# A change to a kernel

A Trainium2 kernel in raw Bass. Each change is traced through the code before it is run; then its result is given, and at the end why.

## The inputs

From the reference program:

~~~python
kernel_name = 'mk_decoder_preln_d1_seqx_r4_f0c10a'
~~~

The reference program's inputs, by name, type and shape:

~~~text
x: float32 [8, 256, 512]
ctx_2048: float32 [8, 256, 512]
mask_BxS2_if1: int32 [8, 256]
L0_attn_w_qkv: float32 [1536, 512]
L0_attn_w_swiglu: float32 [4096, 512]
L0_attn_w_out: float32 [512, 2048]
L0_xattn_w_q: float32 [512, 512]
L0_xattn_w_k: float32 [128, 512]
L0_xattn_w_v: float32 [128, 512]
L0_xattn_w_o: float32 [512, 512]
L0_xattn_b_o: float32 [512]
L0_ffn_gate_w: float32 [8, 512]
L0_ffn_w1: float32 [8, 256, 512]
L0_ffn_w2: float32 [8, 512, 256]
L0_ffn_w3: float32 [8, 256, 512]
L0_ffn_ws1: float32 [256, 512]
L0_ffn_ws2: float32 [512, 256]
L0_ffn_ws3: float32 [256, 512]
~~~

## The kernel

This version passes the check below. Parts that the changes do not touch are left out, as marked.

~~~python
from contextlib import ExitStack
import concourse.bass as bass
from concourse import mybir
from concourse.alu_op_type import AluOpType as ALU
ACT = mybir.ActivationFunctionType
AX = mybir.AxisListType
F32 = mybir.dt.float32
F32R = mybir.dt.float32r
U32 = mybir.dt.uint32
I32 = mybir.dt.int32
P = 128
D = 512
KB = D // P
BATCH, SEQ = 8, 256
TPB = SEQ // P
TILES = BATCH * TPB
DFF = 2048
GROUP = 256
JB = GROUP // P
MLP_GROUPS = DFF // GROUP
EXPERTS = 8
# ... lines 22 to 27 stand in the diff
UNITS = 3 * KVG
LN_EPS = 1e-5
RMS_EPS = 1.1920929e-07
MASKED = -1e37
SLOT_QKV, SLOT_MLP, SLOT_X = 0, 2, 2 + MLP_GROUPS
SLOT_O = SLOT_X + 1
SLOT_MOE = SLOT_X + 2
SLOTS = SLOT_MOE + 1 + EXPERTS
def after(eng, sem, value):
    if not (isinstance(value, int) and value <= 0):
        eng.wait_ge(sem, value)
# ... lines 39 to 42 left out
    if name[0] == "n":
        return "own" if name[1] == "0" else "out"
    return "out" if name[:2] in ("oT", "wo") else "in"
ORDER = list(PIECES.values())
PIECE_BANKS = 2
IN_BANK = [len(ORDER[k::PIECE_BANKS]) for k in range(PIECE_BANKS)]
# ... lines 49 to 54 stand in the diff
        return 4 * quad + r, range(4), 0
    j, part = divmod(r - 4, 2)
    return 4 * quad + j, range(2 * part, 2 * part + 2), 1
QUAD_ENDS = (3, 11, 15, 23)
def hold(eng, sem, value, settled):
    eng.wait_ge(sem, value)
    eng.sem_inc(settled, 1)
class Chain:
    def __init__(self, eng, sem, base=0, per=None, settled=None):
        self.eng, self.sem, self.base, self.n, self.per, self.settled = eng, sem, base, 0, per, settled
    def mark(self, ins):
        self.n += 1
        ins.then_inc(self.sem, 1)
        return self.n
    def wait(self, n):
        self.eng.wait_ge(self.sem, self.base + n)
        if self.settled is not None:
            self.eng.sem_inc(self.settled, 1)
    def link(self, ins):
        self.wait(self.mark(ins))
    def done(self):
        assert self.per is None or self.n == self.per, (self.n, self.per)
def decoder_layer(nc: bass.Bass, x, weights, ctx_t, mask, out):
    with ExitStack() as es:
        start = (nc.sbuf_base + 63) // 64 * 64
        place = [start]
        def at(name, shape, dt, off=None):
            size = 4
            for n in shape[1:]:
                size *= n
            if off is None:
                off = place[0]
                place[0] += (size + 31) // 32 * 32
            assert off + size <= nc.sbuf_usable_end, (name, off + size)
            return nc.alloc_sbuf_tensor_at(name, shape, dt, offset=off)
        acc = at("acc", [P, TILES, D], F32)
        feat_at = place[0]
        feat = at("feat", [P, 2, KB, BATCH * SEQ], F32R)
        wsplit = at("wsplit", [P, 2, 2, SLOT], F32R)
        raw0_at = place[0]
        wraw = at("wraw", [P, 2, SLOT], F32)
        raw1_at = raw0_at + 4 * SLOT
        ident = at("ident", [P, P], F32)
# ... lines 98 to 104 stand in the diff
        iota8 = at("iota8", [P, EXPERTS], F32)
        comb = at("comb", [P, TILES, EXPERTS], F32)
        stats = at("stats", [P, TPB, 6], F32)
        mv = at("mv", [P, TPB, 2], F32)
        ln = at("ln", [P, TPB, 8], F32)
        rq = at("rq", [P, 8], F32)
        sums = at("sums", [P, 4], F32)
# ... lines 112 to 126 stand in the diff
        sg = at("sg", [P, JB, CHUNK], F32)
        mlp_end = place[0]
        hd = at("hd", [P, TPC, D], F32)
        gl = at("gl", [P, 8, TPC, EXPERTS], F32)
        gs = at("gs", [P, 4, TPC], F32)
        gi = at("gi", [P, TPC, EXPERTS], U32)
        region(temp_at)
        q4 = at("q4", [P, HEADS, 4, HD], F32)
        v32 = at("v32", [P, 2, TPB, KVG, 2 * HD], F32)
# ... lines 136 to 159 left out
        assert place[0] <= feat_at + 65536
        ps = es.enter_context(nc.psum_tensor("ps", [P, 8, 512], F32))
        names = set()
        def sem(name):
            assert name not in names
            names.add(name)
            return es.enter_context(nc.semaphore(name))
        raw_loaded = [sem(f"raw_loaded{p}") for p in range(2)]
        w_ready = [sem(f"w_ready{p}") for p in range(2)]
        w_free = [sem(f"w_free{p}") for p in range(2)]
        pool_self = sem("pool_self")
# ... lines 171 to 181 stand in the diff
            "S", "mx", "P", "PT_ps", "O", "o_raw", "n_ps", "rden")}
        piece_read = [sem(f"c_piece_read{k}") for k in range(PIECE_BANKS)]
        PT_read = [sem(f"c_PT_read{k}") for k in range(2)]
        d = {n: sem("d_" + n) for n in (
            "iota", "stats", "rstd", "h", "hT_ps", "hT_hi", "hT", "dve", "pool", "logit", "copied", "shifted", "ex")}
        mlp = [{n: sem(f"mlp{i}_{n}") for n in ("up", "silu", "m", "hi", "lo", "down", "acc")} for i in range(2)]
        stored = sem("stored")
        block = es.enter_context(nc.Block())
        def slot_block(p, part, at_, n):
            return wsplit[:, p, part, at_:at_ + n]
        @block.sync
        def _(sp):
# ... lines 194 to 203 stand in the diff
            n = SLOT_X // 2
            for p in range(2):
                sp.wait_ge(w_ready[p], n)
                sp.dma_start(wraw[:, p, :], weights[2 * n + p]).then_inc(raw_loaded[p], 16)
            sp.wait_ge(w_ready[0], SLOT_X // 2 + 1)
            for b in range(BATCH):
                after(sp, c["ctx_s"], b)
                sp.dma_start(ctx_raw[:, :, :], ctx_t[b]).then_inc(c["ctx"], 16)
                after(sp, c["mask"], b)
                sp.dma_start(msk_i[:, :], mask[b:b + 1].broadcast_to([P, SEQ])).then_inc(c["mask_i"], 16)
            sp.wait_ge(c["ctx_s"], BATCH)
            sp.wait_ge(c["mask"], BATCH)
            k, n = piece_turn("k4T1", BATCH - 2)
            sp.wait_ge(piece_read[k], n + 1)
            sp.dma_start(wraw[:, 0, :], weights[SLOT_MOE]).then_inc(raw_loaded[0], 16)
            k, n = piece_turn("oT1", BATCH)
            sp.wait_ge(piece_read[k], n + 1)
            sp.dma_start(wraw[:, 1, :], weights[SLOT_MOE + 1]).then_inc(raw_loaded[1], 16)
# ... lines 222 to 228 left out
            for ch in range(CHUNKS):
                sp.wait_ge(mlp[1]["acc"], total - 4 * (CHUNKS - 1 - ch))
                t = slice(ch * TPC, (ch + 1) * TPC)
                sp.dma_start(out_v[:, t, :], acc[:, t, :]).then_inc(stored, 16)
            sp.wait_ge(stored, 16 * CHUNKS)
        @block.gpsimd
        def _(pool):
            nc.gpsimd.memset(half_neg[:, :], -0.5).then_inc(consts, 1)
            nc.gpsimd.memset(tri_f[:, :], 1.0).then_inc(pool_self, 1)
            nc.gpsimd.memset(ident[:, :], 0.0).then_inc(pool_self, 1)
            nc.gpsimd.memset(causal[:, :], 0.0).then_inc(pool_self, 1)
            pool.wait_ge(pool_self, 3)
            nc.gpsimd.affine_select(out=ident[:, :], in_=ident[:, :], compare_op=ALU.not_equal, fill=1.0,
                                    base=0, pattern=[[-1, P]], channel_multiplier=1).then_inc(consts, 1)
            nc.gpsimd.affine_select(out=tri_f[:, 0:P], in_=tri_f[:, 0:P], compare_op=ALU.is_ge, fill=0.0,
                                    base=0, pattern=[[1, P]], channel_multiplier=-1).then_inc(pool_self, 1)
            nc.gpsimd.affine_select(out=causal[:, P:SEQ], in_=causal[:, P:SEQ], compare_op=ALU.is_ge, fill=MASKED,
                                    base=0, pattern=[[-1, P]], channel_multiplier=1).then_inc(consts, 1)
            nc.gpsimd.iota(iota8[:, :], pattern=[[1, EXPERTS]], base=0, channel_multiplier=0,
# ... lines 248 to 319 stand in the diff
            PER_C = 4 + 2 + 2
            def ctx_split(b, ch):
                hold(pool, c["ctx"], 16 * b + 16, pool_held)
                if not isinstance(b, int) or b >= 1:
                    hold(pool, c["kv_ps"], b, pool_held)
                ch.link(nc.gpsimd.tensor_copy(ctx_s[:, 0, :, :], ctx_raw[:, :, :]))
                ch.link(nc.gpsimd.tensor_tensor(out=ctx_s[:, 1, :, :], in0=ctx_raw[:, :, :], in1=ctx_s[:, 0, :, :], op=ALU.subtract))
                pool.sem_inc(c["ctx_s"], 1)
            def batch_c(b, last):
                ch = Chain(pool, c["pool"], b * PER_C + 2, PER_C, pool_held)
                hold(pool, c["stats"], b + 1, pool_held)
# ... lines 331 to 333 left out
                pool.sem_inc(c["rstd"], 1)
# ... lines 335 to 360 left out
        def three(pe, out_, w_hi, w_lo, m_hi, m_lo, first, last):
            nc.tensor.matmul(out_, w_hi, m_hi, start=first, stop=False)
            nc.tensor.matmul(out_, w_lo, m_hi, start=False, stop=False)
            return nc.tensor.matmul(out_, w_hi, m_lo, start=False, stop=last)
        def mlp_pe(pe, s_, groups, slot0, input_ready):
# ... lines 366 to 368 left out
            def up(s, par, ch, first_of_group, wait_n, static0):
                if first_of_group:
                    pe.wait_ge(w_ready[par], wait_n)
                for j in range(JB):
# ... lines 373 to 376 left out
                    for kind in range(2):
                        for k in range(KB):
                            o = ((kind * JB + j) * KB + k) * P
                            mm = three(pe, ps[:, 2 * j + kind, :], slot_block(par, 0, o, P), slot_block(par, 1, o, P),
                                       feat[:, 0, k, ch * CHUNK:(ch + 1) * CHUNK], feat[:, 1, k, ch * CHUNK:(ch + 1) * CHUNK],
                                       k == 0, k == KB - 1)
                    mm.then_inc(s_["up"], 1)
            def down(s, par, ch, static0):
                sp_ = ch % 2
                pe.wait_ge(s_["lo"], JB * s + JB)
                for t in range(TPC):
                    if not static0:
                        pe.wait_ge(s_["acc"], TPC * s + t - 3)
                    for j in range(JB):
                        o = 2 * JB * KB * P + j * D
                        mm = three(pe, ps[:, 4 + t, :], m_s[:, sp_, 0, j, t * P:(t + 1) * P], m_s[:, sp_, 1, j, t * P:(t + 1) * P],
                                   slot_block(par, 0, o, D), slot_block(par, 1, o, D), j == 0, j == JB - 1)
                    mm.then_inc(s_["down"], 1)
                if ch == CHUNKS - 1:
                    pe.sem_inc(w_free[par], 1) if False else None
# ... lines 397 to 453 stand in the diff
                def pair(s, r, g_static, n_expr, parity, last):
                    pass
                par0 = slot0 % 2
                n0 = slot0 // 2
                def steps(s0, count, slot_half, par_first, last, ch0=0):
                    for g in range(count):
                        par = (par_first + g) % 2
                        for ch in range(ch0, CHUNKS):
                            s = s0 + (g * CHUNKS + ch - ch0)
                            final = last and g == count - 1 and ch == CHUNKS - 1
# ... lines 464 to 484 left out
            def piece(name, b, sides):
# ... lines 486 to 516 left out
                elif name[:3] == "q4T":
                    tt, r = int(name[3]), int(name[4])
                    pe.wait_ge(c["q4"], 2 * (b + 1) + tt + 1)
                    for i in range(4):
                        n = 4 * r + i
                        tr = nc.tensor.transpose(bank[:, i * P:(i + 1) * P], q4[:, 2 * n:2 * n + 2, :, :].rearrange("t h r d -> t (h r d)"),
                                                 ident[:, :])
                    tr.then_inc(c["q4T_ps"], 1)
                elif name[:1] == "q":
                    ready(f"hT{tt}")
                    for kb in range(KB):
                        mm = three(pe, bank, hTc[:, tt, 0, kb, :], hTc[:, tt, 1, kb, :],
                                   slot_block(0, 0, kb * D, D), slot_block(0, 1, kb * D, D), kb == 0, kb == KB - 1)
                    mm.then_inc(c["q_ps"], 1)
                elif name[0] == "n":
                    n = 4 * (b - int(name[1])) + 2 * int(name[1]) + tt
                    pe.wait_ge(c["o_raw"], n + 1)
                    for i in range(4):
                        tr = nc.tensor.transpose(bank[:, i * P:(i + 1) * P], o_raw[:, tt, i * P:(i + 1) * P], ident[:, :])
                    tr.then_inc(c["n_ps"], 1)
                elif name[:2] == "oT":
                    ready("n11")
                    for kb in range(KB):
                        tr = nc.tensor.transpose(bank[:, kb * P:(kb + 1) * P], o_tok[par(b, 1)][:, tt, kb * P:(kb + 1) * P], ident[:, :])
                    tr.then_inc(c["oT_ps"], 1)
# ... lines 542 to 549 stand in the diff
                    mm.then_inc(c["wo_ps"], 1)
            parity_now = [0]
            def par(b, back):
                return (parity_now[0] + back) % 2
            def scores(b, u):
                v, heads, tile = unit_of(u)
                after(pe, c["mx"], UNITS * b + u - 1)
                rows = slice(64 * (v % 2), 64 * (v % 2) + 64)
                w = P * (tile + 1)
                for n, i in enumerate(heads):
                    mm = nc.tensor.matmul(ps[:, u % 2, n * w:(n + 1) * w], q4T[rows, par(b, 0), 4 * (v // 2) + i, tile * P:(tile + 1) * P],
                                          k4T[rows, par(b, 0), v // 2, 0:w], start=True, stop=True)
                mm.then_inc(c["S"], 1)
            def probs_t(b, u):
                pe.wait_ge(c["P"], UNITS * b + u + 1)
                after(pe, PT_read[u % 2], UNITS // 2 * b + u // 2)
                for i in range(4):
                    tr = nc.tensor.transpose(ps[:, 2 + u % 2, i * P:(i + 1) * P], sc[:, u % 4, i * P:(i + 1) * P], ident[:, :])
# ... lines 568 to 649 left out
            pe.sem_inc(w_free[1], 1)
# ... lines 651 to 655 left out
        def mlp_act(act, s_):
            def act_step(s, ch, static0):
                for j in range(JB):
                    act.wait_ge(s_["up"], JB * s + j + 1)
                    nc.scalar.activation(sg[:, j, :], ps[:, 2 * j + 1, :], ACT.Silu).then_inc(s_["silu"], 1)
                    act.wait_ge(s_["m"], JB * s + j + 1)
                    if not (isinstance(s, int) and s < 2):
                        act.wait_ge(s_["down"], TPC * s - TPC)
                    nc.scalar.copy(m_s[:, ch % 2, 0, j, :], m_f[:, j, :]).then_inc(s_["hi"], 1)
# ... lines 665 to 708 stand in the diff
                step(s, s % CHUNKS, s == 0)
            with act.Fori(1, MLP_GROUPS // 2) as i:
                for r in range(2 * CHUNKS):
                    step(i * (2 * CHUNKS) + r, r % CHUNKS, False)
            def piece(name, b, pb):
                k, n = piece_turn(name, b)
                bank = ps[:, 6 + k, :]
                if name[:3] == "k4T":
                    t = int(name[3])
                    act.wait_ge(c["k4T_ps"], 2 * (b + 1) + t + 1)
                    nc.scalar.copy(k4T[:, pb, :, t * P:(t + 1) * P], bank.rearrange("p (k n) -> p k n", k=PAIRS)).then_inc(piece_read[k], 1)
                elif name[:3] == "q4T":
                    t, r = int(name[3]), int(name[4])
                    act.wait_ge(c["q4T_ps"], 8 * (b + 1) + 4 * t + r + 1)
                    nc.scalar.copy(q4T[:, pb, 4 * r:4 * r + 4, t * P:(t + 1) * P], bank.rearrange("p (k n) -> p k n", k=4)).then_inc(piece_read[k], 1)
            def exps(b, u):
# ... lines 725 to 727 left out
                for n in range(len(heads)):
                    cols = sc[:, u % 4, n * w:(n + 1) * w]
                    ins = nc.scalar.activation(cols, cols, ACT.Exp, bias=mxs[:, u % 4, n:n + 1], scale=-1.0)
# ... lines 731 to 783 left out
        def mlp_dve(dve, s_, scale_of):
# ... lines 785 to 789 left out
                nc.vector.tensor_tensor(m_s[:, ch % 2, 1, j, :], m_f[:, j, :], m_s[:, ch % 2, 0, j, :], ALU.subtract).then_inc(s_["lo"], 1)
# ... lines 791 to 793 left out
                    nc.vector.tensor_tensor(acc[:, tile, :], ps[:, 4 + t, :], acc[:, tile, :], ALU.add).then_inc(s_["acc"], 1)
# ... lines 795 to 801 left out
            def steps(s0, groups, last, expert, ch0=0):
                for g in range(groups):
                    for ch in range(ch0, CHUNKS):
# ... lines 805 to 807 left out
                        if not (isinstance(s, int) and s < CHUNKS):
                            dve.wait_ge(s_["acc"], TPC * s + TPC - TPC * CHUNKS)
                        for t in range(TPC):
                            tile = ch * TPC + t
                            scale = None
                            if expert is not None:
                                e = expert + g
                                scale = comb[:, tile, e:e + 1] if isinstance(e, int) else comb[:, tile, bass.ds(e, 1)]
                            sums_(s, t, tile, scale)
# ... lines 817 to 827 stand in the diff
                for t in range(TPB):
                    ch.mark(nc.vector.bn_stats(stats[:, t, :], accs(b, t)))
                hold(dve, ch.sem, ch.base + ch.n, dve_held)
                for t in range(TPB):
                    ins = nc.vector.bn_aggr(mv[:, t, :], stats[:, t, :])
# ... lines 833 to 889 stand in the diff
            with dve.Fori(1, MLP_GROUPS // 2 - 1) as i:
                steps(i * (2 * CHUNKS), 2, False, None)
            steps((MLP_GROUPS // 2 - 1) * 2 * CHUNKS, 2, True, None)
            dve.wait_ge(mlp[0]["acc"], TPC * CHUNKS * MLP_GROUPS)
# ... lines 894 to 900 stand in the diff
            def masks(b, pb):
                dve.wait_ge(c["mask_i"], 16 * b + 16)
                nc.vector.tensor_scalar(pad[:, :], msk_i[:, :], 0.0, MASKED, ALU.is_equal, ALU.mult).then_inc(c["pad"], 1)
                dve.wait_ge(c["pad"], b + 1)
                nc.vector.tensor_tensor(msk[:, pb, 0, :], pad[:, 0:P], causal[:, P:SEQ], ALU.add)
                nc.vector.tensor_tensor(msk[:, pb, 1:3, :].rearrange("p a n -> p (a n)"), pad[:, :],
                                        causal[:, :], ALU.add).then_inc(c["mask"], 1)
            def norm_c(b, t):
                nc.vector.bn_stats(stats[:, t, :], accs(b, t)).then_inc(c["dve"], 1)
                hold(dve, c["dve"], 4 * b + 2 * t + 1, dve_held)
                nc.vector.bn_aggr(mv[:, t, :], stats[:, t, :]).then_inc(c["dve"], 1)
                dve.wait_ge(c["dve"], 4 * b + 2 * t + 2)
                if t == TPB - 1:
                    dve.sem_inc(c["stats"], 1)
            def h_c(b, t):
                dve.wait_ge(c["rstd"], b + 1)
                after(dve, c["hT_ps"], 2 * b + t)
                nc.vector.tensor_scalar(hc[:, :], accs(b, t), mv[:, t, 0:1], ln[:, t, 0:1], ALU.subtract, ALU.mult).then_inc(c["h"], 1)
            def piece(name, b, pb):
                k, n = piece_turn(name, b)
                bank = ps[:, 6 + k, :]
# ... lines 922 to 938 left out
                    tile, which, i = (hTc, "hT", b + 1) if name[0] == "h" else (oT, "oT", b - 1)
# ... lines 940 to 1025 left out
                dve.sem_inc(d["stats"], 1)
# ... lines 1027 to 1071 left out
                    nc.vector.tensor_tensor(acc[:, tile, :], ps[:, 4 + t, :], acc[:, tile, :], ALU.add).then_inc(mlp[1]["acc"], 1)
# ... lines 1073 to 1084 left out
    cols = []
# ... lines 1086 to 1089 left out
    return np.concatenate(cols, axis=1)
# ... lines 1091 to 1095 left out
    qkv = f["L0_attn_w_qkv"]
# ... lines 1097 to 1126 left out
~~~

## The check

Each version is built for the chip and then run in the instruction-level simulator with its race detector on. The run must end, and the outputs must be finite and agree with the reference within bounds. A version can fail by a data race, a semaphore race, a deadlock, NaN or inf, wrong values, a read of memory that it has not written, or a refusal by the build. The simulator fills memory that was never written with NaN and refuses most reads of bytes that still belong to an earlier tile. The race detector takes semaphore waits and drains, with what follows from them, as order. Queue order serves between TensorE's matmuls and transposes, except in the row-tile case below; on another engine it does not order a compute instruction's write after an earlier compute instruction's read, whatever the distance. It also counts as data races, when nothing orders them, two engines on one PSUM bank and 32-partition quadrant, reads included; two matmuls from different row tiles of one tiling mode into one bank and quadrant; and two Pool instructions in which different Q7 cores both read or both write the same 16 partitions, the cores being counted from each operand's start partition. A wait on an engine's compute instruction covers its earlier compute instructions. Most reads of SBUF or PSUM bytes last written under another tensor's name are refused, padding included.

## Change 1, to the kernel above

~~~diff
--- before.py
+++ after.py
@@ -22,6 +22,7 @@
 CHUNK = 512
 CHUNKS = BATCH * SEQ // CHUNK
 TPC = CHUNK // P
+PIECE_A = 1024
 SLOT = (2 * JB * KB + JB * KB) * P
 HEADS, KVG, HD = 32, 8, 16
 PAIRS = KVG // 2
@@ -49,6 +50,8 @@
 def piece_turn(name, b):
     at = ORDER.index(name)
     return at % PIECE_BANKS, IN_BANK[at % PIECE_BANKS] * (b + 1) + at // PIECE_BANKS
+def place_a(b_parity, tt):
+    return b_parity if tt == 0 else 2
 def unit_of(u):
     quad, r = divmod(u, UNITS // 2)
     if r < 4:
@@ -98,7 +101,6 @@
         tri = at("tri", [P, 2 * P], F32R)
         causal = at("causal", [P, SEQ], F32)
         half_neg = at("half_neg", [P, 4], F32)
-        ones_row = at("ones_row", [1, P], F32R)
         stats_d = at("stats_d", [P, TPC, 6], F32)
         mv_d = at("mv_d", [P, TPC, 2], F32)
         ln_d = at("ln_d", [P, TPC, 2], F32)
@@ -112,15 +114,16 @@
         temp_at = place[0]
         def region(first):
             place[0] = first
-        ha = at("ha", [P, D], F32)
-        hTa = at("hTa", [P, 2, KB, P], F32R)
-        e_q = at("e_q", [P, TPB, D], F32)
-        w_k = at("w_k", [P, D], F32)
-        wv_f = at("wv_f", [P, D], F32)
-        wv_s = at("wv_s", [P, TPB, 2, 2, D], F32R)
+        hTa = at("hTa", [P, 2, 2, KB, P], F32R)
+        wv_s = at("wv_s", [P, 3, 2, 2, D], F32R)
         wce = at("wce", [P, 2 * SEQ], F32)
         tri_f = at("tri_f", [P, 2 * P], F32, off=place[0])
         den = at("den", [P, 2 * SEQ], F32)
+        region(raw1_at)
+        ha = at("ha", [P, D], F32)
+        e_q = at("e_q", [P, 3, D], F32)
+        w_k = at("w_k", [P, D], F32)
+        wv_f = at("wv_f", [P, D], F32)
         region(temp_at)
         m_s = at("m_s", [P, 2, 2, JB, CHUNK], F32R)
         m_f = at("m_f", [P, JB, CHUNK], F32)
@@ -171,11 +174,12 @@
         pool_held = sem("pool_held")
         dve_held = sem("dve_held")
         consts = sem("consts")
+        piece_loaded = [sem(f"a_piece_loaded{n}") for n in range(2 * SLOT // PIECE_A)]
         x_first = sem("x_first")
         x_rest = sem("x_rest")
         a = {n: sem("a_" + n) for n in (
             "stats", "rstd", "h", "acc", "hT_ps", "hT_hi", "hT", "q", "k", "v", "ssq", "rms", "e", "w",
-            "wv", "split", "pool", "dve", "scan", "wce", "den", "y", "yhi", "yT")}
+            "w_hi", "wv", "wv_hi", "split", "w_hi_piece", "w_piece", "w_sum", "rec", "pool", "dve", "scan", "wce", "den", "y", "yhi", "yT")}
         c = {n: sem("c_" + n) for n in (
             "ones", "ctx", "ctx_s", "mask_i", "pad", "mask", "dve", "pool", "stats", "rstd", "h", "hT_ps", "hT_hi",
             "kv_ps", "kv_hi", "k4T_ps", "q_ps", "q_hi", "q4", "q4T_ps", "oT_ps", "oT_hi", "wo_ps",
@@ -194,10 +198,16 @@
             x_v = x.rearrange("(t p) d -> p t d", p=P)
             out_v = out.rearrange("(t p) d -> p t d", p=P)
             sp.dma_start(acc[:, 0:TPB, :], x_v[:, 0:TPB, :]).then_inc(x_first, 16)
-            for s in range(2):
-                sp.dma_start(wraw[:, s, :], weights[s]).then_inc(raw_loaded[s], 16)
+            for n in range(2 * SLOT // PIECE_A):
+                s, at_ = divmod(n * PIECE_A, SLOT)
+                sp.dma_start(wraw[:, s, at_:at_ + PIECE_A], weights[s, :, at_:at_ + PIECE_A]).then_inc(piece_loaded[n], 16)
             sp.dma_start(acc[:, TPB:TILES, :], x_v[:, TPB:TILES, :]).then_inc(x_rest, 16)
-            with sp.Fori(1, SLOT_X // 2) as n:
+            sp.wait_ge(a["w_piece"], SLOT // PIECE_A)
+            sp.dma_start(wraw[:, 0, :], weights[2]).then_inc(raw_loaded[0], 16)
+            sp.wait_ge(a["split"], TILES)
+            sp.wait_ge(a["scan"], 2 * BATCH)
+            sp.dma_start(wraw[:, 1, :], weights[3]).then_inc(raw_loaded[1], 16)
+            with sp.Fori(2, SLOT_X // 2) as n:
                 for p in range(2):
                     sp.wait_ge(w_ready[p], n)
                     sp.dma_start(wraw[:, p, :], weights[bass.ds(2 * n + p, 1)].rearrange("s p n -> (s p) n")).then_inc(raw_loaded[p], 16)
@@ -248,72 +258,78 @@
                            allow_small_or_imprecise_dtypes=True).then_inc(d["iota"], 1)
             pool.wait_ge(pool_self, 4)
             nc.gpsimd.tensor_copy(tri[:, :], tri_f[:, :]).then_inc(consts, 1)
-            nc.gpsimd.tensor_copy(ones_row[:, :], tri_f[0:1, P:2 * P]).then_inc(consts, 1)
             split_count = [0]
             split_self = sem("split_self")
             def split(p, n, base):
-                hold(pool, raw_loaded[p], 16 * n + 16, pool_held)
+                hold(pool, raw_loaded[p], 16 * n, pool_held)
                 if not isinstance(n, int) or n >= 1:
                     hold(pool, w_free[p], n, pool_held)
                 nc.gpsimd.tensor_copy(wsplit[:, p, 0, :], wraw[:, p, :]).then_inc(split_self, 1)
                 hold(pool, split_self, base + 1, pool_held)
                 nc.gpsimd.tensor_tensor(out=wsplit[:, p, 1, :], in0=wraw[:, p, :], in1=wsplit[:, p, 0, :],
                                         op=ALU.subtract).then_inc(w_ready[p], 1)
-            split(1, 0, 0)
-            PER_A = 2 * 11
+            NORM_OPS, RMS_OPS = 10, 5
+            PER_A = NORM_OPS + TPB * RMS_OPS
             def rstd_a(b, ch):
                 hold(pool, a["stats"], b + 1, pool_held)
-                for t in range(TPB):
-                    m, v = mv[:, t, 0:1], mv[:, t, 1:2]
-                    L = [ln[:, t, i:i + 1] for i in range(8)]
-                    ch.link(nc.gpsimd.tensor_scalar(L[4], v, 1.0, LN_EPS, ALU.mult, ALU.add))
-                    ch.link(nc.gpsimd.tensor_tensor(out=L[0], in0=L[4], in1=half_neg[:, 0:1], op=ALU.pow))
-                    ch.link(nc.gpsimd.tensor_tensor(out=L[5], in0=v, in1=L[0], op=ALU.mult))
-                    ch.link(nc.gpsimd.tensor_tensor(out=L[5], in0=L[5], in1=L[0], op=ALU.mult))
-                    ch.link(nc.gpsimd.tensor_scalar(L[5], L[5], 1.0, RMS_EPS, ALU.mult, ALU.add))
-                    ch.link(nc.gpsimd.tensor_tensor(out=L[6], in0=L[5], in1=half_neg[:, 0:1], op=ALU.pow))
-                    ch.link(nc.gpsimd.tensor_tensor(out=L[1], in0=L[6], in1=L[0], op=ALU.mult))
-                    ch.link(nc.gpsimd.tensor_scalar(L[2], L[0], 1.0, 1.0, ALU.mult, ALU.add))
-                    ch.link(nc.gpsimd.tensor_tensor(out=L[7], in0=m, in1=L[0], op=ALU.mult))
-                    ch.link(nc.gpsimd.tensor_scalar(L[3], L[7], -1.0, 0.0, ALU.mult, ALU.add))
-                    ins = nc.gpsimd.tensor_scalar(L[4], L[3], 1.0, 0.0, ALU.mult, ALU.add)
-                    ch.mark(ins)
+                m, v = mv[:, :, 0:1], mv[:, :, 1:2]
+                L = [ln[:, :, i:i + 1] for i in range(8)]
+                minus_half = half_neg[:, 0:TPB].rearrange("p (t o) -> p t o", o=1)
+                def scaled(out_, in_, mul, add):
+                    ch.mark(nc.gpsimd.tensor_scalar(out_, in_, mul, add, ALU.mult, ALU.add))
+                def both(out_, in0, in1, op):
+                    ch.mark(nc.gpsimd.tensor_tensor(out=out_, in0=in0, in1=in1, op=op))
+                scaled(L[4], v, 1.0, LN_EPS)
+                ch.wait(ch.n)
+                both(L[0], L[4], minus_half, ALU.pow)
+                ch.wait(ch.n)
+                both(L[5], v, L[0], ALU.mult)
+                both(L[7], m, L[0], ALU.mult)
+                scaled(L[2], L[0], 1.0, 1.0)
+                ch.wait(ch.n)
+                both(L[5], L[5], L[0], ALU.mult)
+                scaled(L[3], L[7], -1.0, 0.0)
+                ch.wait(ch.n)
+                scaled(L[5], L[5], 1.0, RMS_EPS)
+                ch.wait(ch.n)
+                both(L[6], L[5], minus_half, ALU.pow)
+                ch.wait(ch.n)
+                both(L[1], L[6], L[0], ALU.mult)
                 ch.wait(ch.n)
                 pool.sem_inc(a["rstd"], 1)
-            PER_T = 14
-            def rms_and_split(b, tt, ch):
-                t = 2 * b + tt
-                for i in range(2):
-                    hold(pool, a["ssq"], 2 * t + i + 1, pool_held)
-                    ch.link(nc.gpsimd.tensor_scalar(rq[:, 2 + i:3 + i], sums[:, i:i + 1], 1.0 / D, RMS_EPS, ALU.mult, ALU.add))
-                    ch.link(nc.gpsimd.tensor_tensor(out=rq[:, 4 + i:5 + i], in0=rq[:, 2 + i:3 + i], in1=half_neg[:, 0:1], op=ALU.pow))
-                    ch.link(nc.gpsimd.tensor_scalar(rq[:, i:i + 1], rq[:, 4 + i:5 + i], [-1.0, 1.0][i], 0.0, ALU.mult, ALU.add))
-                    pool.sem_inc(a["rms"], 1)
-                if not isinstance(b, int) or b >= 1:
-                    hold(pool, a["scan"], 2 * b, pool_held)
-                hold(pool, a["w"], t + 1, pool_held)
-                ch.link(nc.gpsimd.tensor_copy(wv_s[:, tt, 0, 0, :], w_k[:, :]))
-                ch.link(nc.gpsimd.tensor_tensor(out=wv_s[:, tt, 0, 1, :], in0=w_k[:, :], in1=wv_s[:, tt, 0, 0, :], op=ALU.subtract))
-                hold(pool, a["wv"], t + 1, pool_held)
-                ch.link(nc.gpsimd.tensor_copy(wv_s[:, tt, 1, 0, :], wv_f[:, :]))
-                ch.link(nc.gpsimd.tensor_tensor(out=wv_s[:, tt, 1, 1, :], in0=wv_f[:, :], in1=wv_s[:, tt, 1, 0, :], op=ALU.subtract))
-                pool.sem_inc(a["split"], 1)
-            def batch_a(b, last):
-                per = PER_A + 2 * 10
-                ch = Chain(pool, a["pool"], b * per + PER_A, None, pool_held)
+            def rms(t, i, ch):
+                hold(pool, a["ssq"], 2 * t + i + 1, pool_held)
+                ch.link(nc.gpsimd.tensor_scalar(rq[:, 2 + i:3 + i], sums[:, i:i + 1], 1.0 / D, RMS_EPS, ALU.mult, ALU.add))
+                ch.link(nc.gpsimd.tensor_tensor(out=rq[:, i + 4 * (1 - i):i + 4 * (1 - i) + 1], in0=rq[:, 2 + i:3 + i], in1=half_neg[:, 0:1], op=ALU.pow))
+                if i == 0:
+                    ch.link(nc.gpsimd.tensor_scalar(rq[:, 0:1], rq[:, 4:5], -1.0, 0.0, ALU.mult, ALU.add))
+                pool.sem_inc(a["rms"], 1)
+            def batch_a(b, pb, last):
+                ch = Chain(pool, a["pool"], b * PER_A + NORM_OPS, None, pool_held)
                 for tt in range(TPB):
-                    rms_and_split(b, tt, ch)
+                    t = 2 * b + tt
+                    rms(t, 0, ch)
+                    if tt == 0 and not last:
+                        rstd_a(b + 1, ch)
+                    rms(t, 1, ch)
+                    at_ = place_a(pb, tt)
+                    hold(pool, a["w_hi"], t + 1, pool_held)
+                    nc.gpsimd.tensor_tensor(out=wv_s[:, at_, 0, 1, :], in0=w_k[:, :], in1=wv_s[:, at_, 0, 0, :], op=ALU.subtract)
+                    hold(pool, a["wv_hi"], t + 1, pool_held)
+                    nc.gpsimd.tensor_tensor(out=wv_s[:, at_, 1, 1, :], in0=wv_f[:, :], in1=wv_s[:, at_, 1, 0, :],
+                                            op=ALU.subtract).then_inc(a["split"], 1)
                 if not last:
-                    rstd_a(b + 1, ch)
-                    assert ch.n == per, ch.n
-            rstd_a(0, Chain(pool, a["pool"], 0))
-            with pool.Fori(0, BATCH - 1) as b:
-                batch_a(b, False)
-            batch_a(BATCH - 1, True)
+                    assert ch.n == PER_A, ch.n
+            rstd_a(0, Chain(pool, a["pool"], 0, None, pool_held))
+            batch_a(0, 0, False)
+            with pool.Fori(0, BATCH // 2 - 1) as i:
+                for r in range(2):
+                    batch_a(2 * i + (1 + r), (1 + r) % 2, False)
+            batch_a(BATCH - 1, (BATCH - 1) % 2, True)
             with pool.Fori(0, SLOT_X // 2 - 1) as n:
-                split(0, n + 1, 2 * n + 1)
-                split(1, n + 1, 2 * n + 2)
-            base = 1 + 2 * (SLOT_X // 2 - 1)
+                split(0, n + 1, 2 * n)
+                split(1, n + 1, 2 * n + 1)
+            base = 2 * (SLOT_X // 2 - 1)
             split(0, SLOT_X // 2, base)
             split(1, SLOT_X // 2, base + 1)
             base += 2
@@ -397,57 +413,73 @@
             return up, down
         @block.tensor
         def _(pe):
-            pe.wait_ge(consts, 5)
-            def qkv(b, tt):
+            pe.wait_ge(consts, 4)
+            def transposes(b, tt):
+                pe.wait_ge(a["h"], 2 * b + tt + 1)
+                for k in range(KB):
+                    tr = nc.tensor.transpose(ps[:, 7 * tt, k * P:(k + 1) * P], ha[:, k * P:(k + 1) * P], ident[:, :])
+                tr.then_inc(a["hT_ps"], 1)
+            def project(b, tt, i):
                 t = 2 * b + tt
-                hb = 0 if tt == 0 else 7
-                pe.wait_ge(a["h"], t + 1)
+                name, freed = (("q", "e"), ("k", "w_hi"), ("v", "wv"))[i]
+                if i == 0:
+                    pe.wait_ge(a["hT"], t + 1)
+                after(pe, a[freed], t)
                 for k in range(KB):
-                    tr = nc.tensor.transpose(ps[:, hb, k * P:(k + 1) * P], ha[:, k * P:(k + 1) * P], ident[:, :])
-                tr.then_inc(a["hT_ps"], 1)
-                pe.wait_ge(a["hT"], t + 1)
-                for i, (name, freed) in enumerate((("q", "e"), ("k", "w"), ("v", "wv"))):
-                    if not isinstance(b, int) or b + tt >= 1:
-                        pe.wait_ge(a[freed], t)
-                    for k in range(KB):
-                        col = (i * KB + k) * D
-                        p, o = col // SLOT, col % SLOT
-                        mm = three(pe, ps[:, 1 + i, :], hTa[:, 0, k, :], hTa[:, 1, k, :],
-                                   slot_block(p, 0, o, D), slot_block(p, 1, o, D), k == 0, k == KB - 1)
-                    mm.then_inc(a[name], 1)
-            def scan(b, half):
+                    col = (i * KB + k) * D
+                    p, o = col // SLOT, col % SLOT
+                    if isinstance(b, int) and t == 0:
+                        pe.wait_ge(a["w_piece"], col // PIECE_A + 1)
+                    mm = three(pe, ps[:, 1 + i, :], hTa[:, tt, 0, k, :], hTa[:, tt, 1, k, :],
+                               slot_block(p, 0, o, D), slot_block(p, 1, o, D), k == 0, k == KB - 1)
+                mm.then_inc(a[name], 1)
+            def scan(b, pb, half):
                 s = 2 * b + half
                 if half == 0:
                     pe.wait_ge(a["split"], 2 * b + 2)
-                if not (isinstance(b, int) and b == 0 and half == 0):
-                    pe.wait_ge(a["y"], s)
-                for bank, kind in ((4, 1), (5, 0)):
+                    pe.wait_ge(a["e"], 2 * b + 2)
+                after(pe, a["y"], s)
+                at0, at1 = place_a(pb, 0), place_a(pb, 1)
+                for bank, kind in ((5, 0), (4, 1)):
                     for i in range(2):
                         blk = slice((2 * half + i) * P, (2 * half + i + 1) * P)
                         o = ps[:, bank, i * SEQ:(i + 1) * SEQ]
-                        nc.tensor.matmul(o, wv_s[:, 0, kind, 0, blk], tri[:, :], start=True, stop=False)
-                        nc.tensor.matmul(o, wv_s[:, 0, kind, 1, blk], tri[:, :], start=False, stop=False)
+                        nc.tensor.matmul(o, wv_s[:, at0, kind, 0, blk], tri[:, :], start=True, stop=False)
+                        nc.tensor.matmul(o, wv_s[:, at0, kind, 1, blk], tri[:, :], start=False, stop=False)
                         o1 = ps[:, bank, i * SEQ + P:(i + 1) * SEQ]
-                        nc.tensor.matmul(o1, wv_s[:, 1, kind, 0, blk], tri[:, 0:P], start=False, stop=False)
-                        nc.tensor.matmul(o1, wv_s[:, 1, kind, 1, blk], tri[:, 0:P], start=False, stop=True)
+                        nc.tensor.matmul(o1, wv_s[:, at1, kind, 0, blk], tri[:, 0:P], start=False, stop=False)
+                        mm = nc.tensor.matmul(o1, wv_s[:, at1, kind, 1, blk], tri[:, 0:P], start=False, stop=True)
+                    if kind == 0:
+                        mm.then_inc(a["w_sum"], 1)
                 for i in range(2):
                     blk = slice((2 * half + i) * P, (2 * half + i + 1) * P)
                     for tt in range(TPB):
-                        tr = nc.tensor.transpose(ps[:, 6, i * SEQ + tt * P:i * SEQ + (tt + 1) * P], e_q[:, tt, blk], ident[:, :])
+                        tr = nc.tensor.transpose(ps[:, 6, i * SEQ + tt * P:i * SEQ + (tt + 1) * P], e_q[:, place_a(pb, tt), blk], ident[:, :])
                 tr.then_inc(a["scan"], 1)
-            pe.wait_ge(w_ready[0], 1)
-            pe.wait_ge(w_ready[1], 1)
-            qkv(0, 0)
-            qkv(0, 1)
-            with pe.Fori(0, BATCH - 1) as b:
-                scan(b, 0)
-                scan(b, 1)
-                qkv(b + 1, 0)
-                qkv(b + 1, 1)
+            def batch_a(b, pb, first, last):
+                project(b, 0, 0)
+                project(b, 0, 1)
+                transposes(b, 1)
+                if not first:
+                    scan(b - 1, 1 - pb, 0)
+                project(b, 0, 2)
+                project(b, 1, 0)
+                if not last:
+                    transposes(b + 1, 0)
+                if not first:
+                    scan(b - 1, 1 - pb, 1)
+                project(b, 1, 1)
+                project(b, 1, 2)
+            transposes(0, 0)
+            batch_a(0, 0, True, False)
+            with pe.Fori(0, BATCH // 2 - 1) as i:
+                for r in range(2):
+                    batch_a(2 * i + (1 + r), (1 + r) % 2, False, False)
+            batch_a(BATCH - 1, (BATCH - 1) % 2, False, True)
             pe.sem_inc(w_free[0], 1)
             pe.sem_inc(w_free[1], 1)
-            scan(BATCH - 1, 0)
-            scan(BATCH - 1, 1)
+            for half in range(2):
+                scan(BATCH - 1, (BATCH - 1) % 2, half)
             def run_mlp(s_, groups, slot0, before_up):
                 up, down = mlp_pe(pe, s_, groups, slot0, None)
                 last_group = groups - 1
@@ -542,8 +574,8 @@
                 else:
                     ready(f"oT{tt}")
                     bo = KB * (D + EXPERTS)
-                    nc.tensor.matmul(bank, ones_row[:, :], wsplit[0:1, 1, 0, bo:bo + D], start=True, stop=False)
-                    nc.tensor.matmul(bank, ones_row[:, :], wsplit[0:1, 1, 1, bo:bo + D], start=False, stop=False)
+                    nc.tensor.matmul(bank, tri[0:1, P:2 * P], wsplit[0:1, 1, 0, bo:bo + D], start=True, stop=False)
+                    nc.tensor.matmul(bank, tri[0:1, P:2 * P], wsplit[0:1, 1, 1, bo:bo + D], start=False, stop=False)
                     for kb in range(KB):
                         mm = three(pe, bank, oT[:, tt, 0, kb, :], oT[:, tt, 1, kb, :],
                                    slot_block(1, 0, kb * D, D), slot_block(1, 1, kb * D, D), False, kb == KB - 1)
@@ -665,44 +697,72 @@
             return act_step
         @block.scalar
         def _(act):
-            def tile_a(b, tt):
+            def hT_hi(b, tt):
                 t = 2 * b + tt
-                hb = 0 if tt == 0 else 7
                 act.wait_ge(a["hT_ps"], t + 1)
-                if not isinstance(b, int) or b + tt >= 1:
-                    act.wait_ge(a["v"], t)
-                nc.scalar.copy(hTa[:, 0, :, :], ps[:, hb, :]).then_inc(a["hT_hi"], 1)
-                act.wait_ge(a["q"], t + 1)
-                if (not isinstance(b, int)) or b >= 1:
-                    act.wait_ge(a["scan"], 2 * b)
-                nc.scalar.activation(e_q[:, tt, :], ps[:, 1, :], ACT.Square, accum_out=sums[:, 0:1]).then_inc(a["ssq"], 1)
+                after(act, a["v"], t - 1)
+                nc.scalar.copy(hTa[:, tt, 0, :, :], ps[:, 7 * tt, :]).then_inc(a["hT_hi"], 1)
+            def squares(b, pb, tt, i, out_):
+                t = 2 * b + tt
+                act.wait_ge(a[("q", "k")[i]], t + 1)
+                nc.scalar.activation(out_, ps[:, 1 + i, :], ACT.Square, accum_out=sums[:, i:i + 1]).then_inc(a["ssq"], 1)
+            def exp_q(b, pb, tt):
+                t = 2 * b + tt
+                after(act, a["scan"], 2 * b - 2 if tt == 0 else 2 * b)
+                squares(b, pb, tt, 0, e_q[:, place_a(pb, tt), :])
                 act.wait_ge(a["rms"], 2 * t + 1)
-                nc.scalar.activation(e_q[:, tt, :], ps[:, 1, :], ACT.Exp, scale=rq[:, 0:1]).then_inc(a["e"], 1)
-                act.wait_ge(a["k"], t + 1)
-                if not isinstance(b, int) or b + tt >= 1:
-                    act.wait_ge(a["split"], t)
-                nc.scalar.activation(w_k[:, :], ps[:, 2, :], ACT.Square, accum_out=sums[:, 1:2]).then_inc(a["ssq"], 1)
+                nc.scalar.activation(e_q[:, place_a(pb, tt), :], ps[:, 1, :], ACT.Exp, scale=rq[:, 0:1]).then_inc(a["e"], 1)
+            def exp_k(b, pb, tt, between=None):
+                t = 2 * b + tt
+                after(act, a["split"], t)
+                squares(b, pb, tt, 1, w_k[:, :])
+                if between:
+                    between()
                 act.wait_ge(a["rms"], 2 * t + 2)
                 nc.scalar.activation(w_k[:, :], ps[:, 2, :], ACT.Exp, scale=rq[:, 1:2]).then_inc(a["w"], 1)
-            def scan_a(b, half):
+                act.wait_ge(a["w"], t + 1)
+                nc.scalar.activation(wv_s[:, place_a(pb, tt), 0, 0, :], w_k[:, :], ACT.Copy).then_inc(a["w_hi"], 1)
+            def wv_hi(b, pb, tt):
+                act.wait_ge(a["wv"], 2 * b + tt + 1)
+                nc.scalar.copy(wv_s[:, place_a(pb, tt), 1, 0, :], wv_f[:, :]).then_inc(a["wv_hi"], 1)
+            def w_cum(b, half):
                 s = 2 * b + half
-                act.wait_ge(a["scan"], s + 1)
-                if not (isinstance(b, int) and b == 0 and half == 0):
-                    act.wait_ge(a["den"], s)
+                act.wait_ge(a["w_sum"], s + 1)
+                after(act, a["den"], s)
                 nc.scalar.activation(wce[:, :], ps[:, 5, :], ACT.Copy, bias=1e-6).then_inc(a["wce"], 1)
-                act.wait_ge(a["y"], s + 1)
-                dst = feat[:, 0, 2 * half:2 * half + 2, bass.ds(b * SEQ, SEQ)] if not isinstance(b, int) else \
-                    feat[:, 0, 2 * half:2 * half + 2, b * SEQ:(b + 1) * SEQ]
-                nc.scalar.copy(dst, den[:, :].rearrange("p (k n) -> p k n", k=2)).then_inc(a["yhi"], 1)
-            tile_a(0, 0)
-            tile_a(0, 1)
-            with act.Fori(0, BATCH - 1) as b:
-                scan_a(b, 0)
-                scan_a(b, 1)
-                tile_a(b + 1, 0)
-                tile_a(b + 1, 1)
-            scan_a(BATCH - 1, 0)
-            scan_a(BATCH - 1, 1)
+            def y_hi(b, half):
+                act.wait_ge(a["y"], 2 * b + half + 1)
+                cols = slice(b * SEQ, (b + 1) * SEQ) if isinstance(b, int) else bass.ds(b * SEQ, SEQ)
+                nc.scalar.copy(feat[:, 0, 2 * half:2 * half + 2, cols], den[:, :].rearrange("p (k n) -> p k n", k=2)).then_inc(a["yhi"], 1)
+            def batch_a(b, pb, first, last):
+                exp_q(b, pb, 0)
+                hT_hi(b, 1)
+                exp_k(b, pb, 0, None if first else lambda: w_cum(b - 1, 0))
+                if not first:
+                    y_hi(b - 1, 0)
+                wv_hi(b, pb, 0)
+                if not last:
+                    hT_hi(b + 1, 0)
+                exp_q(b, pb, 1)
+                if not first:
+                    w_cum(b - 1, 1)
+                exp_k(b, pb, 1)
+                if not first:
+                    y_hi(b - 1, 1)
+                wv_hi(b, pb, 1)
+            hT_hi(0, 0)
+            for n in range(2 * SLOT // PIECE_A):
+                s, at_ = divmod(n * PIECE_A, SLOT)
+                act.wait_ge(piece_loaded[n], 16)
+                nc.scalar.copy(wsplit[:, s, 0, at_:at_ + PIECE_A], wraw[:, s, at_:at_ + PIECE_A]).then_inc(a["w_hi_piece"], 1)
+            batch_a(0, 0, True, False)
+            with act.Fori(0, BATCH // 2 - 1) as i:
+                for r in range(2):
+                    batch_a(2 * i + (1 + r), (1 + r) % 2, False, False)
+            batch_a(BATCH - 1, (BATCH - 1) % 2, False, True)
+            for half in range(2):
+                w_cum(BATCH - 1, half)
+                y_hi(BATCH - 1, half)
             act.wait_ge(a["yT"], 2 * BATCH)
             step = mlp_act(act, mlp[0])
             for s in range(2 * CHUNKS):
@@ -817,11 +877,6 @@
             return head, steps
         @block.vector
         def _(dve):
-            dve.wait_ge(raw_loaded[0], 16)
-            ch0 = Chain(dve, a["dve"], 0)
-            ch0.link(nc.vector.tensor_copy(wsplit[:, 0, 0, :], wraw[:, 0, :]))
-            nc.vector.tensor_tensor(wsplit[:, 0, 1, :], wraw[:, 0, :], wsplit[:, 0, 0, :], ALU.subtract).then_inc(w_ready[0], 1)
-            DVE0 = 1
             def accs(b, tt):
                 return acc[:, 2 * b + tt, :] if isinstance(b, int) else acc[:, bass.ds(2 * b + tt, 1), :].rearrange("p o d -> p (o d)")
             def norm_stats(b, s_, ch):
@@ -833,57 +888,85 @@
                     ch.mark(ins)
                 ch.wait(ch.n)
                 dve.sem_inc(s_, 1)
-            def norm_a(b, ch):
-                norm_stats(b, a["stats"], ch)
+            def h_a(b, tt):
+                after(dve, a["hT_ps"], 2 * b + tt)
                 dve.wait_ge(a["rstd"], b + 1)
-            def tile_a(b, tt, ch):
+                nc.vector.tensor_scalar(ha[:, :], accs(b, tt), mv[:, tt, 0:1], ln[:, tt, 1:2], ALU.subtract, ALU.mult).then_inc(a["h"], 1)
+            def residual_a(b):
+                dve.wait_ge(a["h"], 2 * b + TPB)
+                for tt in range(TPB):
+                    nc.vector.tensor_scalar(accs(b, tt), accs(b, tt), ln[:, tt, 2:3], ln[:, tt, 3:4], ALU.mult, ALU.add).then_inc(a["acc"], 1)
+            def hT_lo(b, tt):
+                dve.wait_ge(a["hT_hi"], 2 * b + tt + 1)
+                hi, lo = (hTa[:, tt, part, :, :].rearrange("p k n -> p (k n)") for part in range(2))
+                nc.vector.tensor_tensor(lo, ps[:, 7 * tt, :], hi, ALU.subtract).then_inc(a["hT"], 1)
+            def w_times_v(b, tt):
                 t = 2 * b + tt
-                first = isinstance(b, int) and b + tt == 0
-                if not first:
-                    dve.wait_ge(a["hT_ps"], t)
-                nc.vector.tensor_scalar(ha[:, :], accs(b, tt), mv[:, tt, 0:1], ln[:, tt, 1:2], ALU.subtract, ALU.mult).then_inc(a["h"], 1)
-                dve.wait_ge(a["h"], t + 1)
-                nc.vector.tensor_scalar(accs(b, tt), accs(b, tt), ln[:, tt, 2:3], ln[:, tt, 3:4], ALU.mult, ALU.add).then_inc(a["acc"], 1)
-                hb = 0 if tt == 0 else 7
-                dve.wait_ge(a["hT_hi"], t + 1)
-                nc.vector.tensor_tensor(hTa[:, 1, :, :].rearrange("p k n -> p (k n)"), ps[:, hb, :],
-                                        hTa[:, 0, :, :].rearrange("p k n -> p (k n)"), ALU.subtract).then_inc(a["hT"], 1)
                 dve.wait_ge(a["v"], t + 1)
                 dve.wait_ge(a["w"], t + 1)
-                if not first:
-                    dve.wait_ge(a["split"], t)
+                after(dve, a["split"], t)
                 nc.vector.tensor_tensor(wv_f[:, :], ps[:, 3, :], w_k[:, :], ALU.mult).then_inc(a["wv"], 1)
-            def scan_a(b, half):
+            def y_a(b, half):
                 s = 2 * b + half
+                dve.wait_ge(a["scan"], s + 1)
                 dve.wait_ge(a["wce"], s + 1)
-                if not (isinstance(b, int) and b == 0 and half == 0):
-                    dve.wait_ge(a["yT"], s)
+                after(dve, a["yT"], s)
                 nc.vector.scalar_tensor_tensor(out=den[:, :], in0=ps[:, 6, :], scalar=1.0, in1=wce[:, :], op0=ALU.add,
                                                op1=ALU.mult).then_inc(a["den"], 1)
                 dve.wait_ge(a["den"], s + 1)
-                nc.vector.reciprocal(den[:, :], den[:, :]).then_inc(rec_done, 1)
-                dve.wait_ge(rec_done, s + 1)
+                nc.vector.reciprocal(den[:, :], den[:, :]).then_inc(a["rec"], 1)
+                dve.wait_ge(a["rec"], s + 1)
                 nc.vector.tensor_tensor(den[:, :], ps[:, 4, :], den[:, :], ALU.mult).then_inc(a["y"], 1)
-                dve.wait_ge(a["yhi"], s + 1)
+            def y_lo(b, half):
+                dve.wait_ge(a["yhi"], 2 * b + half + 1)
                 cols = slice(b * SEQ, (b + 1) * SEQ) if isinstance(b, int) else bass.ds(b * SEQ, SEQ)
                 nc.vector.tensor_tensor(feat[:, 1, 2 * half:2 * half + 2, cols], den[:, :].rearrange("p (k n) -> p k n", k=2),
                                         feat[:, 0, 2 * half:2 * half + 2, cols], ALU.subtract).then_inc(a["yT"], 1)
-            rec_done = sem("a_rec")
+            def batch_a(b, first, last):
+                residual_a(b)
+                if not last:
+                    norm_stats(b + 1, a["stats"], Chain(dve, a["dve"], 4 * b + 4))
+                hT_lo(b, 1)
+                if not first:
+                    y_a(b - 1, 0)
+                if not last:
+                    h_a(b + 1, 0)
+                w_times_v(b, 0)
+                if not last:
+                    hT_lo(b + 1, 0)
+                if not first:
+                    y_lo(b - 1, 0)
+                if not last:
+                    h_a(b + 1, 1)
+                if not first:
+                    y_a(b - 1, 1)
+                w_times_v(b, 1)
+                if not first:
+                    y_lo(b - 1, 1)
             dve.wait_ge(x_first, 16)
-            norm_a(0, Chain(dve, a["dve"], DVE0))
-            tile_a(0, 0, None)
-            tile_a(0, 1, None)
-            dve.wait_ge(x_rest, 16)
-            with dve.Fori(0, BATCH - 1) as b:
-                norm_a(b + 1, Chain(dve, a["dve"], b * 4 + (DVE0 + 4)))
-                scan_a(b, 0)
-                scan_a(b, 1)
-                tile_a(b + 1, 0, None)
-                tile_a(b + 1, 1, None)
-            scan_a(BATCH - 1, 0)
-            scan_a(BATCH - 1, 1)
-            dve.wait_ge(a["yT"], 2 * BATCH)
-            dve.wait_ge(a["acc"], TILES)
+            norm_stats(0, a["stats"], Chain(dve, a["dve"], 0))
+            for n in range(2 * SLOT // PIECE_A):
+                s, at_ = divmod(n * PIECE_A, SLOT)
+                if n == 1:
+                    h_a(0, 0)
+                    hT_lo(0, 0)
+                if n == 2:
+                    h_a(0, 1)
+                    dve.wait_ge(x_rest, 16)
+                dve.wait_ge(a["w_hi_piece"], n + 1)
+                nc.vector.tensor_tensor(wsplit[:, s, 1, at_:at_ + PIECE_A], wraw[:, s, at_:at_ + PIECE_A],
+                                        wsplit[:, s, 0, at_:at_ + PIECE_A], ALU.subtract).then_inc(a["w_piece"], 1)
+            dve.wait_ge(a["w_piece"], 2 * SLOT // PIECE_A)
+            dve.sem_inc(w_ready[0], 1)
+            dve.sem_inc(w_ready[1], 1)
+            batch_a(0, True, False)
+            with dve.Fori(0, BATCH // 2 - 1) as i:
+                for r in range(2):
+                    batch_a(2 * i + (1 + r), False, False)
+            batch_a(BATCH - 1, False, True)
+            for half in range(2):
+                y_a(BATCH - 1, half)
+                y_lo(BATCH - 1, half)
             head, steps = mlp_dve(dve, mlp[0], None)
             head(0, 0)
             steps(0, 2, False, None)
@@ -894,7 +977,7 @@
             nc.vector.memset(v32[:, :, :, :, HD:2 * HD], 0.0).then_inc(c["ones"], 1)
             dve.wait_ge(c["ones"], 1)
             nc.vector.memset(v32[:, :, :, :, HD:HD + 1], 1.0).then_inc(c["ones"], 1)
-            dve.wait_ge(consts, 5)
+            dve.wait_ge(consts, 4)
             dve.wait_ge(w_ready[0], SLOT_X // 2 + 1)
             dve.wait_ge(w_ready[1], SLOT_X // 2 + 1)
             dve.wait_ge(c["ones"], 2)
~~~

### Trace

Step 1. The diff in order, without judgement.
- Constants: `PIECE_A = 1024`. `SLOT` = (2·2·4 + 2·4)·128 = 3072, so `2 * SLOT // PIECE_A` = 6 pieces. `place_a` picks one of three slots.
- SBUF: `ones_row` removed. `hTa` and `wv_s` grow. `ha`, `e_q`, `w_k`, `wv_f` move to `region(raw1_at)`.
- Semaphores: six `a_piece_loaded`, and `w_hi`, `wv_hi`, `w_hi_piece`, `w_piece`, `w_sum`, `rec`.
- SP: slots 0 and 1 load in pieces. Slots 2 and 3 wait for `w_piece`, `split`, `scan`. The Fori starts at 2.
- Pool: `split` waits for `16 * n`. The rstd ops cover both tiles, and the hi copies leave for ACT.
- PE: `consts` 4, and a pipelined `transposes` / `project` / `scan` order. The wo bias uses `tri[0:1, P:2 * P]`.
- ACT: `hT_hi(0, 0)`, then six hi piece copies, then the batches.
- DVE: statistics, then six lo pieces with `h_a` and `hT_lo` interleaved, then the batches.

Step 2. Space at `raw1_at`: `ha` 2048 B, `e_q` 3·2048 = 6144 B, `w_k` 2048 B, `wv_f` 2048 B, total 12288 B. One raw slot is 4·3072 = 12288 B, so the fit is exact. `hTa` is 2·2·4·128·4 = 8192 B and `wv_s` is 3·2·2·512·4 = 24576 B. The temp region held 2048+4096+4096+2048+2048+16384 = 30720 B in these tensors before and holds 32768 B now. That growth is small.

Step 3. `consts`: increments come from `half_neg`, `ident`, `causal` and `tri`, which makes four. The fifth belonged to the removed `ones_row`. `pe.wait_ge(consts, 4)` and the DVE wait of 4 agree. `tri[0:1, P:2 * P]` copies the columns of `tri_f` that stay 1.0, because the affine select touches only 0:P. The new operand has one partition and dtype F32R, like the old one.

Step 4. Raw load counts: slot 2 brings `raw_loaded[0]` to 16, and pool's first `split(0, 1, 0)` holds for 16·1. `w_ready[0]` was raised to 1 by DVE and this split makes it 2. SP at n = 2 waits for `w_ready` 2 and loads slot 4. These counts agree.

Step 5. Startup on each engine. Can each first wait be met? SP issues `x_first` and six piece DMAs with no wait before them, then `x_rest`, then blocks on `w_piece` >= 3. The DMAs finish by themselves.

DVE passes `x_first` and runs `norm_stats(0, ...)`, which raises `a["stats"]` to 1. Pool completes its constants, and `rstd_a(0, ...)` needs `stats` 1. It writes `L[4]`, `L[0]`, `L[5]`/`L[7]`/`L[2]`, `L[5]`/`L[3]`, `L[5]`, `L[6]`, `L[1]`. That is 1+1+3+2+1+1+1 = 10 marks = `NORM_OPS`, with a wait between dependent groups. `a["rstd"]` becomes 1. Pool then stops in `rms(0, 0)` on `ssq` 1, which comes from ACT.

Step 6. DVE enters its piece loop at n = 0. Neither `if n == 1:` nor `if n == 2:` applies. The next line is `dve.wait_ge(a["w_hi_piece"], n + 1)`, so DVE needs `w_hi_piece` >= 1. Who raises it? Only `nc.scalar.copy(wsplit[:, s, 0, at_:at_ + PIECE_A], ...).then_inc(a["w_hi_piece"], 1)` on ACT.

Step 7. Does ACT reach that copy? The call before its loop is `hT_hi(0, 0)`, whose first line is `act.wait_ge(a["hT_ps"], t + 1)`, that is `hT_ps` >= 1. The wait sits in ACT's own instruction stream ahead of the piece copies, so none of them can issue before it passes. The other line, `after(act, a["v"], t - 1)`, emits nothing at t = 0.

Step 8. Does PE raise `hT_ps`? Its first call after `consts` is `transposes(0, 0)`, which begins `pe.wait_ge(a["h"], 2 * b + tt + 1)`, so it needs `h` >= 1. The increment of `hT_ps` sits on the last transpose after that wait. No other line raises it.

Step 9. Does anything raise `h`? Only `h_a` does, and its first call is `h_a(0, 0)` under `if n == 1:`. DVE reaches it only after the whole n = 0 body, including the wait of step 6. The cycle is therefore:
- DVE at n = 0 waits for `w_hi_piece` 1, from ACT;
- ACT waits for `hT_ps` 1, from PE;
- PE waits for `h` 1, from DVE at n = 1.
`a["h"]`, `a["hT_ps"]` and `a["w_hi_piece"]` all stay at 0. DMA arrival times do not alter this. SP and Pool are blocked behind the same three engines.

Step 10. Aliasing, for the case that startup were to proceed. Piece 3 is `divmod(3072, 3072)` = (1, 0), so its DMA writes `wraw[:, 1, 0:1024]`. `ha` covers columns 0:512 of that raw slot. `h_a(0, 0)` at n = 1 waits for `hT_ps` (nothing at 0) and `rstd`, never for `piece_loaded[3]`. The DMA and the DVE write would be unordered, and ACT would later read `ha` bytes under the name `wraw`. Likewise `e_q` slot 0 covers columns 512:1024. ACT's first Square waits for `q` 1, which needs only `w_piece` 2, while DVE may still read piece 3. These are data races, but the first needs `h_a(0, 0)` to issue and the second needs ACT past its loop. The cycle stops both.

Step 11. Remaining places, briefly. In steady state ACT's `hT_hi(b, 1)` needs `transposes(b, 1)`, which needs `h` 2b+2 from DVE's `h_a(b, 1)` in the preceding batch, so no cycle is seen there. `hTa` has a half per `tt`, and its rewrite waits for `v` >= t - 1, the last reader of that half. The `w_k` and `wv_f` rewrites wait for `split` >= t, and the in-order ACT stream puts a wait on `wv_hi` progress through pool's `split` increment. `PER_A` = 10 + 2·5 = 20 matches 10 marks plus 3+2 per tile.

Step 12. Weighing. The aliasing of step 10 is a real hazard but lies behind instructions that never issue. The three-way wait of steps 6 to 9 holds on every schedule and comes before any write to `ha`. The forecast is a deadlock at startup, with DVE, ACT and PE blocked on `w_hi_piece`, `hT_ps` and `h`.

Verdict before the run: it deadlocks (chance of passing: 2 in 100).

### Result

The version deadlocked.

~~~text
DeadlockException: Deadlock detected!
simulate(): machine quiescent with 29 timeline(s) still parked — deadlock:
  core 0 I-115: parked on SemWait { wait: SyncWait { sync_type: semaphore, id: 137, ant_name: Some("a_w_piece"), wait_mode: sem_ge_imm, wait_value: Some(3), wait_reg: None }, receive_overhead_ns: 0 }
  core 0 I-262: parked on SemWait { wait: SyncWait { sync_type: semaphore, id: 128, ant_name: Some("a_ssq"), wait_mode: sem_ge_imm, wait_value: Some(1), wait_reg: None }, receive_overhead_ns: 8 }
  core 0 I-8039: parked on SemWait { wait: SyncWait { sync_type: semaphore, id: 122, ant_name: Some("a_hT_ps"), wait_mode: sem_ge_imm, wait_value: Some(1), wait_reg: None }, receive_overhead_ns: 8 }
[cut]
~~~

## Trying a fix

Steps 6 to 9 found this: `I-8039` parked on `a_hT_ps` 1 is ACT, while SP's `a_w_piece` 3 and Pool's `a_ssq` 1 are downstream. The repair must break that cycle without exposing step 10's aliasing, so `ha` needs `w_piece` 4 and `w_k` needs 6.

~~~diff
--- before.py
+++ after.py
@@ -751,9 +751,10 @@
                     y_hi(b - 1, 1)
                 wv_hi(b, pb, 1)
-            hT_hi(0, 0)
             for n in range(2 * SLOT // PIECE_A):
                 s, at_ = divmod(n * PIECE_A, SLOT)
                 act.wait_ge(piece_loaded[n], 16)
                 nc.scalar.copy(wsplit[:, s, 0, at_:at_ + PIECE_A], wraw[:, s, at_:at_ + PIECE_A]).then_inc(a["w_hi_piece"], 1)
+            hT_hi(0, 0)
+            act.wait_ge(a["w_piece"], 2 * SLOT // PIECE_A)
             batch_a(0, 0, True, False)
             with act.Fori(0, BATCH // 2 - 1) as i:
@@ -948,8 +949,9 @@
             for n in range(2 * SLOT // PIECE_A):
                 s, at_ = divmod(n * PIECE_A, SLOT)
-                if n == 1:
+                if n == 4:
+                    dve.wait_ge(a["w_piece"], n)
                     h_a(0, 0)
+                if n == 5:
                     hT_lo(0, 0)
-                if n == 2:
                     h_a(0, 1)
                     dve.wait_ge(x_rest, 16)
~~~

ACT's piece copies now wait only for DMAs, so DVE reaches `h_a(0, 0)`; `hT_hi(0, 0)` then feeds `hT_lo(0, 0)` before piece 5. The `w_piece` 4 wait orders `ha` after the DMA and both readers of piece 3. The wait for 6 protects `w_k`, since `k` 1 implies only 5. No semaphore total or space changes. The remaining risk is a fault in the pipelined batches or in left-out lines, which the deadlock hid. Chance of passing: 83 in 100.

The patched version passed the check.

The run confirms that startup ends and that no race is reported; the patched version was not run on a chip. The patch cures the fault. It gives up the overlap of `h_a(0, 0)` and the first transposes with the early pieces. The wait for 6 also delays `exp_q(0, 0, 0)` and `hT_hi(0, 1)`, and could stand in `exp_k` before its first Square. No run tested that wait or the wait for 4 alone.

## Why change 1 failed

Each engine takes its waits in its own order, so no wait may stand ahead of an increment that its own satisfaction depends on. That rule comes from the code. Before the change DVE split slot 0 after `raw_loaded[0]` alone and Pool split slot 1, so ACT took no part, and `ha` had bytes apart from `wraw`. The Trainium skill's page "Debugging Trainium Hangs" names unsatisfiable semaphore waits as a cause of hangs, so a chip would hang too (not run).

The trace in hindsight. The forecast was right, and steps 6 to 9 decided it.

Neither hazard of step 10, where the weight pieces share bytes with `ha` and `e_q`, was tested by the failing run. The patched version keeps the shared bytes and orders their reuse by `w_piece`. By the same reading `w_k` lies on piece 5, which step 10 does not list. The deadlock message settles that Pool gets past `rstd_a(0, ...)` to its first `ssq` wait.

To carry over. When startup work is cut into pieces handed from one engine to another and other work is interleaved, list each engine's waits in program order up to the first increment that its partners need, and look for a ring at the first trip. If the pieces share bytes with that other work, check next that each first write is ordered, by its own wait or through a chain of waits, after every reader of the piece beneath it.
